# A change to a kernel

A Trainium2 kernel in raw Bass for eight cores. Each change is traced through the code before it is run; then its result is given, and at the end why.

## The inputs

From the reference program:

~~~python
kernel_name = 'mk_recurrent_d1_jaxref_1024_2bf1dd'
~~~

The reference program's inputs, by name, type and shape, before any split over the cores:

~~~text
L0_attn_u: float32 [8, 4096, 1024]
L0_attn_in_proj_w: float32 [4240, 1024]
L0_attn_conv_w: float32 [2176, 4]
L0_attn_conv_b: float32 [2176]
L0_attn_conv_w_bw: float32 [2176, 4]
L0_attn_conv_b_bw: float32 [2176]
L0_attn_dt_bias: float32 [16]
L0_attn_dt_bias_bw: float32 [16]
L0_attn_A_log: float32 [16]
L0_attn_A_b_log: float32 [16]
L0_attn_D: float32 [16]
L0_attn_D_b: float32 [16]
L0_attn_norm_w: float32 [2048]
L0_attn_out_proj_w: float32 [1024, 2048]
L0_ffn_weight: float32 [1024, 1024]
L0_ffn_bias: float32 [1024]
~~~

## The kernel

This version passes the check below. Parts that the changes do not touch are left out, as marked.

~~~python
import numpy as np
import ml_dtypes
from contextlib import ExitStack
import concourse.bass as bass
import concourse.mybir as mybir
from concourse.bass_utils import run_bass_kernel_spmd
F32 = mybir.dt.float32
BF16 = mybir.dt.bfloat16
FP8 = mybir.dt.float8e4
I32 = mybir.dt.int32
AF = mybir.ActivationFunctionType
ALU = mybir.AluOpType
BF = ml_dtypes.bfloat16
D = 1024
L = 4096
DIN = 2048
NH = 16
G = 256
NG = L // G
Q = 128
NC = L // Q
# ... lines 22 to 24 left out
ENGINES = ("pe", "act", "dve", "pool", "sp")
class Unit:
    def __init__(self, eng, steps, after, us, land, table, slot, turn, rank):
        self.eng, self.steps, self.after = eng, steps, after
        self.us, self.land, self.table, self.slot = us, land, table, slot
        self.turn, self.rank = turn, rank
        self.value = 0
        self.waits = []
        self.seen = {}
def flat(tokens):
    for t in tokens:
        if t is None:
            continue
        if isinstance(t, (list, tuple)):
            yield from flat(t)
        else:
            yield t
class Plan:
    def __init__(self):
        self.units = []
        self.turn = 0
        self.rank = None
    def put(self, eng, steps, after, us, table=None):
        if not isinstance(steps, list):
            steps = [steps]
        rank = self.turn if self.rank is None else self.rank
        land = 0.25 if eng == "pe" else 0.12
        self.units.append(Unit(eng, steps, sorted(set(flat(after))), us, land, table, None,
                               self.turn, rank))
        return len(self.units) - 1
    def dma(self, eng, slot, step, after, kb, us=0.5, rate=180.0, lat=None):
        land = lat or 2.0 + kb / rate
        rank = self.turn if self.rank is None else self.rank
        self.units.append(Unit(eng, [step], sorted(set(flat(after))), us, land, None, slot,
                               self.turn, rank))
        return len(self.units) - 1
# ... lines 61 to 76 left out
    def queues(self):
        n = len(self.units)
        left = [len(u.after) for u in self.units]
        nexts = [[] for _ in range(n)]
# ... lines 81 to 88 left out
        free = dict.fromkeys(ENGINES, 0.0)
        can = {e: [] for e in ENGINES}
        table = None
        phase = sorted(u.turn for u in self.units if u.table)
# ... lines 93 to 96 left out
        for _ in range(n):
            best = None
            for e in ENGINES:
                ready = can[e]
                if e == "act":
                    ready = [x for x in ready if not self.units[x[0]].table
                             or self.units[x[0]].turn <= phase[0]]
                if ready:
                    at = max(free[e], min(t for _, t in ready))
                    if best is None or at < best[0]:
# ... lines 107 to 109 left out
            def rank(x):
                return self.units[x[0]].rank, x[0]
            pick = min(now, key=rank)
# ... lines 113 to 115 left out
            cost = u.us
            self.settle(i, know[e], count)
            cost += (0.1 if e == "pe" else 0.06) * len(u.waits)
            if u.table is not None and u.table != table:
# ... lines 120 to 122 left out
            free[e] = at + cost
            done[i] = at + cost + u.land
            order[e].append(i)
            if e == "act" and u.table:
                phase.remove(u.turn)
# ... lines 128 to 132 left out
    def emit(self, eng, handle, sems, queue):
        units = [self.units[i] for i in queue]
        early = [[] for _ in units]
# ... lines 136 to 139 left out
        for n, u in enumerate(units):
# ... lines 141 to 143 left out
            for k, step in enumerate(u.steps):
                if k == len(u.steps) - (4 if u.us < 1.2 else 2):
# ... lines 146 to 149 left out
class Ring:
    def __init__(self, name, bufs):
        self.name, self.bufs = name, bufs
        self.free = [[] for _ in bufs]
        self.n = 0
    def take(self):
        i = self.n % len(self.bufs)
        self.n += 1
        return i, self.bufs[i], self.free[i]
    def give(self, i, tokens):
        self.free[i] = list(flat([tokens]))
    def all_free(self):
        return list(flat(self.free))
def pe_us(cols):
    return cols / 2300.0
def act_us(n):
    return 0.18 + n * 0.00083
# ... lines 167 to 174 left out
def build_consts():
    c = {}
    c["c_i128"] = np.eye(128, dtype=BF)
# ... lines 178 to 183 left out
    rh = np.zeros((2, 128, NH, 128), dtype=BF)
    for i in range(3):
        for h in range(NH):
# ... lines 187 to 190 left out
    c["c_rh"] = rh.reshape(2, 128, NH * 128)
# ... lines 192 to 206 left out
def record(nc, dr, A, PS):
    P = Plan()
    put, dma = P.put, P.dma
    ar = A("ar", [128, 8 * 2320 + 8 * 2048], BF16)
    WX = 0
# ... lines 212 to 214 left out
    i128 = A("i128", [128, 128], BF16)
# ... lines 216 to 218 left out
    ddiag = A("ddiag", [128, NH, 128], BF16)
    dvt = A("dvt", [128, NH], F32)
# ... lines 221 to 226 left out
    stats = A("stats", [128, NC, 4], F32)
    dtall = A("dtall", [128, NC, NH], F32)
    ub = [A(f"u{i}", [128, D], F32) for i in range(2)]
    bns = A("bns", [128, 2, 12], F32)
    xn = A("xn", [128, D], BF16)
    xt = [A(f"xt{i}", [128, 8, G], BF16) for i in range(2)]
    stg = [A(f"stg{i}", [128, 4, 264], BF16) for i in range(5)]
    sbc = [A(f"sbc{i}", [128, 1, 264], BF16) for i in range(2)]
    cvx = [A(f"cvx{i}", [128, 4, G], BF16) for i in range(2)]
    cvb = [A(f"cvb{i}", [128, 2, G], BF16) for i in range(2)]
    xtm = [A(f"xtm{i}", [128, NH, 2, 128], BF16) for i in range(2)]
# ... lines 238 to 244 stand in the diff
    stmp = A("stmp", [128, 1024], F32)
    yzb = [A(f"yz{i}", [128, DIN], BF16) for i in range(3)]
    sq = A("sq", [128, 1024], BF16)
    rhb = [A("rh", [128, DIN], BF16)]
    lts = [A(f"lts{i}", [128, 2, 2, 128], BF16) for i in range(2)]
    ltt = [A("ltt", [128, 2, 128], BF16)]
    spl = [A("spl", [128, 2, 2, 64], BF16)]
    cbm = [A(f"cbm{i}", [128, G], BF16) for i in range(2)]
# ... lines 253 to 261 left out
    ybb = A("yb", [128, DIN], BF16)
    ytb = A("yt", [128, DIN], BF16)
    xd2 = A("xd2", [128, DIN], BF16)
    xdn = xd2[:, 0:D]
    xdt = [xd2[:, D:DIN].rearrange("p (k t) -> p k t", k=8)]
# ... lines 267 to 274 left out
    CV = Ring("cv", [ps[:, 1024:2048]])
    SC = Ring("sc", [ps[:, 2048:3072], ps[:, 3072:4096]])
    U = Ring("u", ub)
    XT = Ring("xt", xt)
    STG = Ring("stg", stg)
    SBC = Ring("sbc", sbc)
    CVX = Ring("cvx", cvx)
    CVB = Ring("cvb", cvb)
    XTM = Ring("xtm", xtm)
    BTM = Ring("btm", btm)
    SZ = Ring("sz", szb)
    E = Ring("e", eb)
    GC = Ring("gc", gcb)
    GB = Ring("g", gb)
    BW = Ring("bw", bwb)
    ST = Ring("st", stt)
    YZ = Ring("yz", yzb[:2])
    UM = Ring("um", [yzb[2][:].bitcast(F32)])
# ... lines 293 to 296 left out
    CBM = Ring("cbm", cbm)
    DEC = Ring("dec", dec)
    SMS = Ring("sms", sm)
    W = Ring("w", wb)
    RR = Ring("rr", rr)
    QS = Ring("qs", qs)
    XDN = Ring("xdn", [xdn])
    XDT = Ring("xdt", xdt)
    XN = Ring("xn", [xn])
    SQ = Ring("sq", [sq])
    STMP = Ring("stmp", [stmp])
# ... lines 308 to 313 stand in the diff
            kw["bias"] = bias
        if scale is not None:
            kw["scale"] = scale
        if accum is not None:
            kw["accum_out"] = accum
        return lambda e: e.activation(out, in_, func, **kw)
    def tt(out, a, b, op):
        return lambda e: e.tensor_tensor(out, a, b, op=op)
    def ts(out, a, s1, op0, s2=None, op1=None):
        if op1 is None:
            return lambda e: e.tensor_scalar(out, a, s1, None, op0=op0)
        return lambda e: e.tensor_scalar(out, a, s1, s2, op0=op0, op1=op1)
    def stt_(out, a, s, b, op0, op1):
        return lambda e: e.scalar_tensor_tensor(out, a, s, b, op0=op0, op1=op1)
    def cp(out, a):
# ... lines 329 to 338 stand in the diff
    k_dtb = dma("sp", "k7", go(dbt[:], dr["dtb"][1]), [], 16, lat=12.0)
    k_tri = dma("sp", "k1", go(tri[:], dr["c_tri"][1]), [], 64, lat=14.0)
    k_onf = dma("sp", "k2", go(onesf[:], dr["c_onesf"]), [], 64, lat=16.0)
# ... lines 342 to 347 stand in the diff
    k_cst = [c0, c1, c2]
    epsb, oneb, tinyb = cst[:, 0:1], cst[:, 1:2], cst[:, 2:3]
    wxb = [ar[:, WX + b * 2048:WX + (b + 1) * 2048].rearrange("p (k m) -> p k m", k=8)
           for b in range(9)]
    wxb[8] = ar[:, WX + 8 * 2048:WX + 8 * 2048 + 1024].rearrange("p (k m) -> p k m", k=8)
# ... lines 353 to 365 stand in the diff
    for i in range(2):
# ... lines 367 to 374 stand in the diff
    tok = k_fb
    P.rank = 3
    for i in range(3):
        c_ = put("dve", cp(fbh[:, i, :], fbs[:]), [tok], 0.19)
        if i < 2:
            tok = put("dve", tt(fbs[:], fbs[:], fbh[:, i, :], ALU.subtract), [c_], 0.19)
    k_fbd = dma("sp", "k14", go(dr["fbd"].rearrange("i (p j) -> p i j", p=128), fbh[:]), [c_], 6)
    P.rank = None
# ... lines 383 to 391 left out
    def head_params(k_al, k_dv, after, after_dd):
        a = put("act", act(nega[:], nega[:], AF.Exp), [k_al, after], 0.3, table="exp")
        b = put("dve", ts(nega[:], nega[:], -1.0, ALU.mult), [a], 0.19)
        P.rank = P.turn + 1.5
        dd = put("dve", tt(
            ddiag[:], i128[:].unsqueeze(1).broadcast_to([128, NH, 128]),
            dvt[:].unsqueeze(2).broadcast_to([128, NH, 128]), ALU.mult),
# ... lines 399 to 411 stand in the diff
        a = put("dve", lambda e: e.bn_stats(bn[:, 0:6], u[:, 0:512]), [t_u], dve1(512))
        b = put("dve", lambda e: e.bn_stats(bn[:, 6:12], u[:, 512:1024]), [t_u], dve1(512))
        c = put("dve", lambda e: e.bn_aggr(stats[:, ci, 0:2], bn), [a, b], 0.21)
        d = put("act", act(stats[:, ci, 2:3], stats[:, ci, 1:2], AF.Ln, bias=epsb),
                [c, k_cst], 0.3, table="exp")
        f = put("act", act(stats[:, ci, 2:3], stats[:, ci, 2:3], AF.Exp, scale=-0.5), [d], 0.3,
                table="exp")
        xi, x, xfree = XN.take()
# ... lines 420 to 438 stand in the diff
    def decays(g, t_dt, par, prev):
        si, s, sfree = SMS.take()
        dts = dtall[:, 2 * g:2 * g + 2, :].rearrange("p c h -> p (c h)")
        x, nx, e1, l1, dt, ln, aa, b32, cums, cumt = [s[:, j, :] for j in range(10)]
        wx_ = e1
        v1 = put("dve", tt(x, dts, dbt[:], ALU.add), [t_dt, par["dtb"], sfree], 0.19)
        v2 = put("dve", stt_(nx, x, -1.0, x, ALU.mult, ALU.min), [v1], 0.19)
# ... lines 446 to 449 left out
        v4 = put("dve", tt(aa, dt, nega[:], ALU.mult), [v3, par["nega"]], 0.19)
        pi, pj, pfree = prev or CV.take()
        p1 = put("pe", [mm(pj[:, 512:544], tri[:], aa, True, True),
                        mm(pj[:, 544:576], onesf[:], aa, True, True)],
                 [v4, par["tri"], k_onf, pfree], 0.5)
        li, sp, lfree = SPL.take()
        wi, w, wfree = W.take()
        sview = sp
        v6 = put("dve", cp(s[:, 8:10, :].rearrange("p a b -> p (a b)"), pj[:, 512:576]), [p1], 0.22)
# ... lines 459 to 467 left out
        src, tmp, tok = s[:, 7:9, :], s[:, 0:2, :], [v5, v6]
        for i in range(3):
            dst = sview[:, :, :, i * 16:(i + 1) * 16].rearrange("p c q h -> p q c h")
            src4 = src.rearrange("p q (c h) -> p q c h", c=2)
            parts = put("dve", cp(dst, src4), [tok, lfree], 0.21)
            if i < 2:
                tok = put("dve", tt(tmp.rearrange("p q (c h) -> p q c h", c=2), src4, dst,
                                    ALU.subtract), [parts], 0.22)
                src = tmp
        SMS.give(si, [v4, parts, a4, a5])
        ji, lj, jfree = LTT.take()
        t1 = dma("sp", "ltt", go(lj[:], sp[:].rearrange("p c q f -> p (c q f)").rearrange(
            "p (m f) -> p m f", f=128), transpose=True), [parts, a5, jfree], 64, us=1.2,
            rate=100.0)
        SPL.give(li, [t1])
        ri, scr, rfree = SCR.take()
        t2 = dma("sp", f"scw{ri}", go(scr.rearrange("c r t -> r c t"), lj[64:128, :, :]),
                 [t1, rfree], 32, rate=27.0)
        ti, lt, tfree = LTS.take()
        t3 = put("dve", cp(lt[0:56, :, :, :],
# ... lines 488 to 491 left out
        trh = dma("sp", "rh", go(
            rh[48:56, :], scr.rearrange("c (i h) t -> (c i) (h t)", i=4)), [t2, hfree], 32,
            rate=20.0)
        gi, gt, gfree = GB.take()
        tg = [dma("sp", f"g{gi}{j}", go(
            gt[j * 64:(j + 1) * 64, :, :],
            scr[:, 48 + 8 * j:56 + 8 * j, :].rearrange("c a t -> c (a t)").unsqueeze(0)
            .broadcast_to([64, 2, 1024])), [t2, gfree], 256, rate=80.0) for j in range(2)]
# ... lines 500 to 506 stand in the diff
            self.z, self.par, self.anchor = z, par, anchor
            self.es, self.ds, self.ys, self.gates, self.sqs, self.ms = [], [], [], [], [], []
        def factors(self):
            c, dc, cg = self.c, self.dc, self.cg
            csl = slice(c * Q, (c + 1) * Q)
            _, gt, tg = dc["g"]
            g3 = gt[:, c, :].rearrange("p (a t) -> p a t", a=8)
            self.cf_i, self.cf, free = GC.take()
            self.v0 = put("dve", tt(
                self.cf[:].rearrange("p (a t) -> p a t", a=8), g3,
                cg["cvb"][:, 1, csl].unsqueeze(1).broadcast_to([128, 8, 128]), ALU.mult),
                [tg, cg["t_cvb"], free], dve2(1024))
            self.de_i, self.de, free = DEC.take()
            self.v0b = put("dve", cp(
                self.de[:].unsqueeze(2), g3[:, :, self.anchor:self.anchor + 1]),
                [tg, free], 0.19)
            self.bw_i, self.bw, free = BW.take()
            self.x0 = put("pool", tt(
                self.bw[:].rearrange("p (h n) -> p h n", h=NH),
                self.bg[:, c, 0:64].unsqueeze(1).broadcast_to([128, NH, 64]),
                dc["w"][:, c * 16:(c + 1) * 16].unsqueeze(2).broadcast_to([128, NH, 64]), ALU.mult),
                [cg["t_bt"], dc["t_w"], free], pool_us(1024))
            self.uses = [self.v0, self.v0b]
        def weights(self, hf):
            c, dc = self.c, self.dc
            _, rh, trh = dc["rh"]
            cb, a0 = self.cg["cb"]
            si, sp, sfree = SC.take()
            steps = []
            sp3 = sp.rearrange("p (h t) -> p h t", h=8)
            rh3 = rh[:].rearrange("p (h t) -> p h t", h=NH)
# ... lines 538 to 543 left out
            p1 = put("pe", steps, [dc["t_lt"], trh, sfree], pe_us(1024))
            self.ds.append(p1)
            ei, e, efree = E.take()
            a1 = put("act", act(e[:], sp, AF.Exp), [p1, efree], act_us(1024), table="exp")
            SC.give(si, [a1])
            e3 = e[:].rearrange("p (h t) -> p h t", h=8)
            v1 = put("dve", tt(e3, e3, cb[:, c * Q:(c + 1) * Q].unsqueeze(1)
                               .broadcast_to([128, 8, 128]), ALU.mult), [a1, a0], dve2(1024))
            v2 = put("dve", tt(e3, e3, ddiag[:, hf * 8:(hf + 1) * 8, :], ALU.add),
                     [v1, self.par["dd"]], dve2(1024))
            self.ms.append(v1)
            self.es.append((ei, e, v2))
        def outputs(self, hf):
            c, xg = self.c, self.xg
            if not hf:
                self.yz_i, self.yz, self.yz_free = YZ.take()
                self.rr_i, self.rr, self.rr_free = RR.take()
                self.st = state["buf"], state["tok"], state["i"]
            yz, rr_, st = self.yz, self.rr, self.st[0]
            z, t_z = self.z
            si, sp, sfree = SC.take()
# ... lines 565 to 572 left out
            p2 = put("pe", steps, [t_e, self.cg["t_x"], sfree], 0.46)
# ... lines 574 to 584 left out
            half = slice(hf * 1024, (hf + 1) * 1024)
            ov = yz[:, half].rearrange("p (a j q) -> p j a q", a=4, j=2)
            zv = z[:, half].rearrange("p (a j q) -> p j a q", a=4, j=2)
            pv = sp.rearrange("p (j a q) -> p j a q", j=2, a=4)
            v3 = put("dve", tt(ov, pv, zv, ALU.mult), [p3, t_z, self.yz_free], dve1(1024))
            SC.give(si, [v3])
            self.gates.append(v3)
            qi, sqb, qfree = SQ.take()
            a3 = put("act", act(sqb[:], yz[:, half], AF.Square, scale=DIN ** -0.5,
                                accum=rr_[:, hf:hf + 1]),
                     [v3, qfree, self.rr_free], act_us(1024) + 0.2)
            SQ.give(qi, [a3])
            self.sqs.append(a3)
        def carry(self):
            c = self.c
            GC.give(self.cf_i, self.ys)
            st, t_st, st_i = self.st
            si, sp, sfree = SC.take()
# ... lines 603 to 609 left out
            self.p4 = put("pe", steps, [self.x0, self.cg["t_x"], sfree], 0.44)
            BW.give(self.bw_i, [self.p4])
            ti, tmp, tfree = STMP.take()
# ... lines 613 to 618 left out
            ni, st2, nfree = ST.take()
            v5 = put("dve", tt(st2[:], sp, tmp[:], ALU.add), [self.p4, x1, nfree], dve1(1024))
            STMP.give(ti, [v5])
            SC.give(si, [v5])
            ST.give(st_i, [self.ys, x1])
            state["i"], state["buf"], state["tok"] = ni, st2, v5
        def norm(self):
# ... lines 626 to 632 left out
            for _ in range(3):
# ... lines 634 to 636 left out
            self.tok = put("dve", ts(yz[:], yz[:], y, ALU.mult), [n, self.sqs], dve4(2048))
            RR.give(self.rr_i, [self.tok])
    def scan_pair(a, b):
# ... lines 640 to 643 left out
        a.outputs(0)
        b.weights(1)
        a.outputs(1)
        a.carry()
        a.norm()
        b.factors()
        b.outputs(0)
# ... lines 651 to 657 stand in the diff
        order = list(range(4))
        bi, bbuf, t_b = bc
        def taps(src, t, n, toks, dst, dtoks):
            ci, banks, cfree = CV.take()
            steps = []
            for i in range(0, n, 2):
                for k in range(4):
                    o = 3 - k if dirn else k + 1
                    for j in range(2):
                        for r in range(2):
                            m = r if j == 0 else 1 - r
                            at = j * 512 + i // 2 * G
                            f, w = (r, i + j) if n == 4 else (j, 0)
                            steps.append(mm(banks[m * 64:(m + 1) * 64, at:at + G],
                                            cd[f * 64:(f + 1) * 64, (t + i + j) * 4 + k, :],
                                            src[f * 64:(f + 1) * 64, w, o:o + G],
                                            k == 0, k == 3))
            p = put("pe", steps, [toks, par["cd"][t // 3], par["cd"][(t + n - 1) // 3], cfree],
                    pe_us(n * 2 * G))
            ev = []
            for j in range(n):
                at = j % 2 * 512 + j // 2 * G
                ev.append(put("act", act(dst[:, j, :], banks[:, at:at + G], AF.Silu,
                                         bias=cbt[:, t + j:t + j + 1]), [p, dtoks, par["cb"]],
                              act_us(G) + 0.09, table="silu"))
            CV.give(ci, ev)
            return p, ev
        vi, vb, vfree = CVB.take()
# ... lines 686 to 692 stand in the diff
        for q in order:
            qbuf, t_q = quarters[q]
# ... lines 695 to 700 stand in the diff
                transpose=True), [ev, xfree], 256, us=1.2, rate=100.0)
            CVX.give(vxi, [t])
            t_x.append(t)
            q_used.append(pq)
        pi, pj, pfree = PJ.take()
        p0 = put("pe", [mm(pj[:, c * Q:(c + 1) * Q], vb[:, 0, c * Q:(c + 1) * Q],
                           vb[:, 1, c * Q:(c + 1) * Q], True, True) for c in range(2)],
                 [toks, pfree], pe_us(300))
        mi, cb, mfree = CBM.take()
        a0 = put("act", act(cb[:], pj[:, 0:G], AF.Copy, scale=0.5), [p0, mfree], act_us(G))
        PJ.give(pi, [a0])
# ... lines 712 to 728 stand in the diff
        h = dma("sp", f"xd{di}", go(d[:], x[:].rearrange("p (k f) -> p k f", k=8),
                                   transpose=True), [t, dfree], 256, us=1.2, rate=100.0)
        XDN.give(i, [h])
        s = dma("sp", f"xds{di}", go(dr["wf"][m], d[:]), [h], 256)
        XDT.give(di, [s])
        wf_stores.append(s)
    v8r = Ring("v8", [v8])
    def quantize(src, toks, ci):
        qi, q, qfree = QS.take()
        mx, sc, s64 = [q[:, j, :] for j in range(3)]
        rq = mx
        s3 = src[:].rearrange("p (b f) -> p b f", b=32)
        a = put("dve", lambda e: e.tensor_reduce(mx.unsqueeze(2), s3, axis=mybir.AxisListType.X,
                                                 op=ALU.max, apply_absolute_value=True),
                [toks, qfree], dve1(1024))
        if ci is None:
            b = put("dve", ts(sc, mx, 1.0 / 7.5, ALU.mult, 1e-30, ALU.max), [a], 0.19)
        else:
            b0 = put("dve", ts(sc, mx, stats[:, ci, 2:3], ALU.mult), [a], 0.19)
            b = put("dve", ts(sc, sc, 1.0 / 7.5, ALU.mult, 1e-30, ALU.max), [b0], 0.19)
        c = put("dve", lambda e: e.reciprocal(rq, sc), [b], 0.35)
        if ci is None:
            d = put("dve", ts(rq, rq, 2.0 ** -6, ALU.mult), [c], 0.19)
        else:
            d = put("dve", ts(rq, rq, stats[:, ci, 2:3], ALU.mult, 2.0 ** -6, ALU.mult), [c], 0.19)
# ... lines 754 to 759 left out
        xi, x, xfree = XDN.take()
        h = put("pool", tt(x[:].rearrange("p (b f) -> p b f", b=32),
                           v[:].rearrange("p (b f) -> p b f", b=32),
                           s64.unsqueeze(2).broadcast_to([128, 32, 32]), ALU.mult),
                [g, f, xfree], pool_us(1024))
        v8r.give(vi, [h])
        QS.give(qi, [h])
# ... lines 767 to 772 stand in the diff
        last_a["ln"] = [x[1] for x in hs]
        return {"xt": (xi, xt_, [x[0] for x in hs], []), "um": [x[2] for x in hs],
                "xd": []}
    def a_decays(g, fr):
        xi, xt_, t_xt, xt_use = fr["xt"]
        cv = CV.take()
        di, dp, dfree = cv
        steps = []
        for c in range(2):
            for k in range(8):
                steps.append(mm(dp[:, c * 16:(c + 1) * 16], xt_[:, k, c * Q:(c + 1) * Q],
                                wdt[:, k, :], k == 0, k == 7))
        p = put("pe", steps, [t_xt, k_wdt, dfree], 16 * 0.026)
        xt_use.append(p)
        t_dt = put("dve", cp(dtall[:, 2 * g:2 * g + 2, :].rearrange("p c h -> p (c h)"),
                             dp[:, 0:32]), [p], 0.19)
        fr["dc"] = decays(g, t_dt, t_par, cv)
    def a_front(g, fr):
        xi, xt_, t_xt, xt_use = fr["xt"]
        si, sb_, sfree = SBC.take()
        pi, pj, pfree = PJ.take()
        steps = [mm(pj[:, 0:G], wxb[8][:, k, :], xt_[:, k, :], k == 0, k == 7) for k in range(8)]
        p = put("pe", steps, [t_xt, k_wx[8], pfree], pe_us(8 * G))
        xt_use.append(p)
        t_sb = put("act", act(sb_[:, 0, 0:G], pj[:, 0:G], AF.Copy), [p, sfree], act_us(G))
        PJ.give(pi, [t_sb])
        if g == NG - 1:
            t_h = put("pool", lambda e: e.memset(sb_[:, :, G:G + 3], 0.0), [sfree], 0.2)
        else:
            hi, nb, nt, keep = halo["bc"]
            t_h = put("pool", cp(sb_[:, :, G:G + 3], nb[:, :, 0:3]), [nt, sfree], 0.2)
            SBC.give(hi, [keep, t_h])
        sp_bc = dma("sp", f"sbs{si}", go(dr["sp_bc"][:, g * G:(g + 1) * G], sb_[:, 0, 0:G]),
                    [t_sb], 64)
# ... lines 807 to 813 stand in the diff
                pi, pj, pfree = PJ.take()
                steps = []
                for j in range(2):
                    for k in range(8):
                        steps.append(mm(pj[:, j * G:(j + 1) * G],
                                        wxb[b][:, k, j * 128:(j + 1) * 128], xt_[:, k, :],
                                        k == 0, k == 7))
                p = put("pe", steps, [t_xt, k_wx[b], pfree], pe_us(16 * G))
                xt_use.append(p)
                a = put("act", act(qb[:, 2 * i:2 * i + 2, 0:G],
                                   pj.rearrange("p (j t) -> p j t", j=2), AF.Copy), [p, qfree],
                        act_us(512))
                PJ.give(pi, [a])
                evs.append(a)
# ... lines 828 to 841 stand in the diff
        spill[g] = {"x": sp_x, "bc": sp_bc, "z": {}, "y": {}, "xd": fr["xd"]}
# ... lines 843 to 849 stand in the diff
        last_a["cd"] = cg["q_used"], cg["bc_used"], cg["t_cvb"]
        fr.update(xm=xm, bm=bm, cg=cg)
    def a_z(g, fr, c):
        xi, xt_, t_xt, xt_use = fr["xt"]
        zi, z, zfree = SZ.take()
        evs = []
        for nq in range(4):
            pi, pj, pfree = PJ.take()
            steps = [mm(pj, xt_[:, k, c * Q:(c + 1) * Q], wzb[nq][:, k, :], k == 0, k == 7)
                     for k in range(8)]
            p = put("pe", steps, [t_xt[1 - c], k_wz[nq], pfree], pe_us(8 * 512))
            xt_use.append(p)
            a = put("act", act(z[:, nq * 512:(nq + 1) * 512], pj, AF.Silu), [p, zfree],
                    act_us(512), table="silu")
            PJ.give(pi, [a])
            evs.append(a)
        s = dma("sp", f"szs{zi}", go(dr["sp_z"][2 * g + c], z[:]), [evs], 512)
        spill[g]["z"][c] = s
        fr["z"][c] = (zi, z, evs, s)
        if c == 0:
            XT.give(xi, xt_use)
        last_a["wz"] = list(xt_use)
    def free_group(fr, scans):
        dc, cg, xm, bm = fr["dc"], fr["cg"], fr["xm"], fr["bm"]
        XTM.give(xm[0], [[s_.p4, s_.ys] for s_ in scans])
        BTM.give(bm[0], [s_.x0 for s_ in scans])
        CVB.give(cg["cvb_i"], [[s_.ys for s_ in scans], cg["t_bt"], cg["t_cb"]])
        CBM.give(cg["cb_i"], [s_.ms for s_ in scans])
        LTS.give(dc["lt_i"], [s_.ds for s_ in scans])
        W.give(dc["w_i"], [s_.x0 for s_ in scans])
        RH.give(dc["rh"][0], [s_.ds for s_ in scans])
        GB.give(dc["g"][0], [s_.uses for s_ in scans])
    def a_scan(g, fr):
        scans = [Scan(c, fr["dc"], fr["cg"], fr["xm"][1], fr["bm"][1], fr["z"][c][1:3], t_par, 0)
                 for c in (1, 0)]
        scan_pair(*scans)
        for sc in scans:
            zi, z, evs, s = fr["z"][sc.c]
            SZ.give(zi, [sc.gates, s])
            t = dma("sp", f"sys{sc.yz_i}", go(dr["sp_y"][2 * g + sc.c], sc.yz[:]), [sc.tok], 512)
            YZ.give(sc.yz_i, [t])
            spill[g]["y"][sc.c] = t
        return scans
    def a_ffn_inputs(g, fr):
# ... lines 894 to 902 stand in the diff
    a_conv(NG - 1, fr[NG - 1])
    P.turn = 0
    fr[NG - 2] = a_norm(NG - 2)
# ... lines 906 to 914 stand in the diff
        scans = a_scan(g, fr[g])
        free_group(fr[g], scans)
        dc = fr[g]["dc"]
        last_a["scan"] = scans
        if g:
            P.rank = P.turn - 0.5
            a_decays(g - 1, fr[g - 1])
            P.rank = None
            if g < NG - 1:
                a_front(g - 1, fr[g - 1])
        if g > 1:
            fr[g - 2] = a_norm(g - 2)
        P.turn = 2 * i + 1
# ... lines 928 to 947 stand in the diff
    YZ.n = 2 * NG
    old = last_a["wx"]
    done_dt = [dc["t_w"], dc["t_lt"]]
    k_cw2 = dma("sp", "k5", go(cwt[:], dr["cw"][0]), [t_cd], 36)
    k_cb2 = dma("sp", "k6", go(cbt[:], dr["cb"][0]), [last_a["cd"], t_par["cb"], CV.all_free()], 9)
    k_dtb2 = dma("sp", "k7", go(dbt[:], dr["dtb"][0]), [done_dt], 16)
    k_al2 = dma("sp", "k8", go(nega[:], dr["alog"][0]), [done_dt], 16)
    k_dv2 = dma("sp", "k9", go(dvt[:], dr["dvec"][0]), [t_dd], 8)
    k_tri2 = dma("sp", "k1", go(tri[:], dr["c_tri"][0]), [done_dt], 64)
    k_rh2 = dma("sp", "k110", go(rhb[0][56:128, :], dr["c_rh"][0, 56:128, :]), [RH.free], 288)
    RH.free = [[k_rh2]]
# ... lines 959 to 964 left out
    t_par = {"cd": t_cd2, "cb": k_cb2, "dtb": k_dtb2, "nega": t_nega2, "dd": t_dd2,
# ... lines 966 to 975 left out
    for r in (YT, YB, GF):
        for i in range(len(r.bufs)):
            r.free[i] = [last_a["wx"]]
    XD = Ring("xdl", [xt[i // 2][:].rearrange("p k t -> p (k t)")[
        :, i % 2 * 1024:(i % 2 + 1) * 1024].rearrange("p (k t) -> p k t", k=8) for i in range(4)])
    XD.free = [XT.free[i // 2] for i in range(4)]
    ost.append(ar[:, gf_o + 2048:gf_o + 3072].bitcast(F32))
    OS = Ring("ost", ost)
    OS.free[1] = [last_a["wx"]]
    U.bufs.append(xd2[:].bitcast(F32))
    U.free.append(list(flat([XDN.free[0], XDT.free[0]])))
    U.n = 0
    outs = []
    def ffn_chunk(ci):
        di, xd_, dfree = XD.take()
        h = dma("sp", f"xdl{di}", go(xd_, dr["sp_xd"][ci]),
                [dfree, spill[ci // 2]["xd"][1 - ci % 2]], 256)
        gi, gf, gfree = GF.take()
        evs, ps_ = [], []
        for nh in range(2):
# ... lines 996 to 1001 left out
            a = put("act", act(gf[:, nh * 512:(nh + 1) * 512], pj, AF.Silu), [p, gfree],
                    act_us(512), table="silu")
            PJ.give(pi, [a])
            evs.append(a)
        XD.give(di, ps_)
        return {"g": (gi, gf, evs)}
    def b_front(g):
        t0 = g * G
        lo = 3 if g == 0 else 0
        si, sb_, sfree = SBC.take()
        t_sb = dma("sp", f"sbl{si}", go(sb_[:, 0, 1 + lo:G + 4],
                                       dr["sp_bc"][:, t0 - 3 + lo:t0 + G]),
                   [sfree, spill[g]["bc"], spill[max(g - 1, 0)]["bc"]], 64)
        tb = [t_sb]
        if g == 0:
            tb.append(put("pool", lambda e: e.memset(sb_[:, :, 0:4], 0.0), [sfree], 0.2))
        bc = (si, sb_, tb)
        quarters, qi_ = [], []
        for q in range(4):
            qi, qb, qfree = STG.take()
            t = dma("sp", f"sxl{qi}", go(qb[:, :, 1 + lo:G + 4],
                                        dr["sp_x"][:, q * 4:(q + 1) * 4, t0 - 3 + lo:t0 + G]),
                    [qfree, spill[g]["x"][q], spill[max(g - 1, 0)]["x"][q]], 256)
            tq = [t]
            if g == 0:
                tq.append(put("pool", lambda e, qb=qb: e.memset(qb[:, :, 0:4], 0.0), [qfree], 0.2))
            quarters.append((qb, tq))
            qi_.append(qi)
        xm, bm = XTM.take(), BTM.take()
        cg = conv_group(0, t_par, quarters, bc, xm, bm)
        for q in range(4):
            STG.give(qi_[q], [cg["q_used"][q]])
        SBC.give(si, [cg["bc_used"]])
        return {"xm": xm, "bm": bm, "cg": cg, "loads": [t_sb, [t[0] for _, t in quarters]]}
    def b_scan(g, fr):
        scans = []
        for c in range(2):
# ... lines 1039 to 1041 left out
            sc = Scan(c, fr["dc"], fr["cg"], fr["xm"][1], fr["bm"][1], (z, [t_z]), t_par, Q - 1)
            sc.z_i = zi
            scans.append(sc)
        scan_pair(*scans)
        for sc in scans:
            SZ.give(sc.z_i, [sc.gates])
        return scans
    def b_sum(g, scans):
        for sc in scans:
# ... lines 1051 to 1054 left out
            v = put("dve", tt(yz[:], yz[:], yb, ALU.add), [sc.tok, t_yb], dve2(2048))
            YB.give(bi, [v])
            yi, yt, yfree = YT.take()
            t_yt = dma("sp", f"yt{yi}", go(yt, yz[:].rearrange("p (k f) -> p k f", k=16),
                                          transpose=True), [v, yfree], 512, us=2.4, rate=150.0)
            YZ.give(sc.yz_i, [t_yt])
            sc.yt = yi, yt, t_yt
    def b_out(g, sc, ff, c):
        ci = 2 * g + c
        yi, yt, t_yt = sc.yt
        ui, u, ufree = U.take()
        t_u = dma("sp", f"u{ui}", go(u[:], dr["u"][ci * Q:(ci + 1) * Q, :]), [ufree], 512)
        gi, gf, t_g = ff["g"]
        us_, mu, pp = [], [], []
        for nh in range(2):
# ... lines 1070 to 1081 left out
            v = put("pool", tt(u[:, hs_], u[:, hs_], o[:, 0:512], ALU.add), [m, t_u],
# ... lines 1083 to 1085 left out
        t_o = dma("sp", f"os{ui}", go(dr["out"][ci * Q:(ci + 1) * Q, :], u[:]), us_, 512)
        YT.give(yi, pp)
        U.give(ui, [t_o])
# ... lines 1089 to 1091 left out
    PO.free, PF.free = [PJ.free[0]], [PJ.free[1]]
    PJ.bufs, PJ.free, PJ.n = PF.bufs, PF.free, 0
    base = P.turn
    P.rank = base - 0.5
    dcs = {0: decays(0, None, t_par, None)}
    P.rank = None
    P.turn = base + 1
# ... lines 1099 to 1102 left out
    for b in range(4):
        k_wo.append(dma("sp", f"wol{b}", go(
            wov[:, b * 4:(b + 1) * 4, :], dr["wob"][:, b * 4:(b + 1) * 4, :]),
            [last_a["wz"], wo_casts, front["loads"], k_wo[b - 1:b]], 1024, lat=6.5))
        for k in range(b * 4, b * 4 + 4):
            w_ = wov[:, k, :]
            if k % 2:
                t_wo.append(put("act", act(w_, w_, AF.Copy, scale=nwt[:, k:k + 1]),
                                [k_wo[b], k_nw], act_us(1024)))
# ... lines 1112 to 1115 left out
    for g in range(NG):
        P.turn = base + 2 * g + 2
        front["dc"] = dcs[g]
        scans = b_scan(g, front)
        free_group(front, scans)
        if g < NG - 1:
            P.rank = P.turn - 0.5
            dcs[g + 1] = decays(g + 1, None, t_par, None)
            P.rank = None
# ... lines 1125 to 1127 left out
        b_sum(g, scans)
        old_scans = scans
        P.turn += 1
        if g < NG - 1:
            front = b_front(g + 1)
        ffs = [ffn_chunk(2 * g + c) for c in range(2)]
    for c in range(2):
        b_out(NG - 1, old_scans[c], ffs[c], c)
    return P
def build_nc():
    nc = bass.Bass("TRN2", target_bir_lowering=False, dynamic_dma_scratch_size=8192)
    dr = {}
    def dram(name, shape, dt, kind):
        dr[name] = nc.dram_tensor(name, shape, dt, kind=kind).ap()
    for name, shape in [("u", [L, D]), ("wx", [8, 128, 8, 256]), ("wbc", [128, 8, 128]), ("wdt", [128, 8, 16]),
                        ("wz", [4, 128, 8, 512]), ("wo", [128, 16, D]), ("fwt", [D, D]),
# ... lines 1144 to 1148 left out
    for name, shape in [("c_i128", [128, 128]), ("c_ii", [128, 64]),
                        ("c_rh", [2, 128, DIN]), ("c_lt", [128, 2, 2, 128]),
                        ("c_spl", [128, 2, 2, 64]), ("c_on3", [128, 128])]:
        dram(name, shape, BF16, "ExternalInput")
    dram("out", [L, D], F32, "ExternalOutput")
    for name, shape in [("sp_x", [128, NH, L]), ("sp_bc", [128, L]), ("sp_z", [NC, 128, DIN]),
                        ("sp_y", [NC, 128, DIN]), ("scr", [3, 2, 64, 128]),
# ... lines 1156 to 1158 left out
    def A(name, shape, dt):
        return nc.sbuf_tensor(name, shape, dt).__enter__()
# ... lines 1161 to 1165 left out
    with ExitStack() as st:
# ... lines 1167 to 1169 left out
        def _(eng):
            plan.emit("sp", eng, sems, order["sp"])
# ... lines 1172 to 1174 left out
        def _(eng):
            plan.emit("act", eng, sems, order["act"])
        @block.vector
        def _(eng):
            plan.emit("dve", eng, sems, order["dve"])
        @block.tensor
        def _(eng):
            plan.emit("pe", eng, sems, order["pe"])
        @block.gpsimd
        def _(eng):
# ... lines 1185 to 1235 left out
~~~

## The check

Each version is built for the chip and then run in the instruction-level simulator with its race detector on. The run must end, and the outputs must be finite and agree with the reference within bounds. A version can fail by a data race, a semaphore race, a deadlock, NaN or inf, wrong values, a read of memory that it has not written, or a refusal by the build. The simulator fills memory that was never written with NaN and refuses most reads of bytes that still belong to an earlier tile.

## Change 1, to the kernel above

~~~diff
--- before.py
+++ after.py
@@ -238,7 +238,8 @@
     btm = [A(f"btm{i}", [128, 2, 128], BF16) for i in range(2)]
     szb = [A(f"sz{i}", [128, DIN], BF16) for i in range(2)]
     eb = [A(f"e{i}", [128, 1024], BF16) for i in range(4)]
-    gcb = [A(f"gc{i}", [128, 1024], BF16) for i in range(2)]
+    gc2 = A("gc", [128, DIN], BF16)
+    gcb = [gc2[:, i * 1024:(i + 1) * 1024] for i in range(2)]
     gb = [A("g", [128, 2, 1024], BF16)]
     bwb = [A(f"bw{i}", [128, 1024], BF16) for i in range(2)]
     stt = [A(f"st{i}", [128, 1024], BF16) for i in range(2)]
@@ -308,6 +309,8 @@
     SCR = Ring("scr", [dr["scr"][i] for i in range(3)])
     def mm(out, lhsT, rhs, start, stop):
         return lambda e: e.matmul(out, lhsT, rhs, start=start, stop=stop)
+    def tr(out, in_, start, stop):
+        return lambda e: e.matmul(out, in_, i128[:], start=start, stop=stop, is_transpose=True)
     def act(out, in_, func, bias=None, scale=None, accum=None):
         kw = {}
         if bias is not None:
@@ -329,10 +332,25 @@
         return lambda e: e.tensor_copy(out, a)
     def go(out, in_, **kw):
         return lambda e: e.dma_start(out=out, in_=in_, **kw)
+    state = {}
+    def start_state():
+        i, buf, free = ST.take()
+        t = put("pool", lambda e: e.memset(buf[:], 0.0), [free], 1.0)
+        state["i"], state["buf"], state["tok"] = i, buf, t
+    def turned(src, n, dst, toks, dfree):
+        si, sp, sfree = SC.take()
+        tp = sp.bitcast(BF16)[:, 0:n * 128]
+        p = put("pe", [tr(tp[:, k * 128:(k + 1) * 128], src[:, k * 128:(k + 1) * 128], k == 0,
+                          k == n - 1) for k in range(n)], [toks, k_i, sfree], 0.07 * n)
+        a = put("act", act(dst, tp.rearrange("p (k t) -> p k t", k=n), AF.Copy), [p, dfree],
+                act_us(n * 128))
+        SC.give(si, [a])
+        return p, a
     t_u0 = []
     for i in range(2):
         t_u0.append(dma("sp", f"u{i}", go(ub[i][:], dr["u"][L - (i + 1) * Q:L - i * Q, :]), [], 512,
-                        lat=6.0 + 2 * i))
+                        lat=5.0 + 2 * i))
+    k_i = dma("sp", "k4", go(i128[:], dr["c_i128"]), [], 32, lat=6.5)
     k_ii = dma("sp", "k0", go(ii[:], dr["c_ii"]), [], 16, lat=8.0)
     k_cw = dma("sp", "k5", go(cwt[:], dr["cw"][1]), [], 36, lat=9.0)
     k_al = dma("sp", "k8", go(nega[:], dr["alog"][1]), [], 16, lat=10.0)
@@ -342,6 +360,10 @@
     k_cb = dma("sp", "k6", go(cbt[:], dr["cb"][1]), [], 9, lat=18.0)
     k_spl = dma("sp", "k12", go(spl[0][:], dr["c_spl"]), [], 128, lat=20.0)
     SPL.free = [[k_spl]]
+    for i in range(2, 4):
+        t_u0.append(dma("sp", f"uy{i}", go(yzb[i - 2][:].bitcast(F32),
+                                          dr["u"][L - (i + 1) * Q:L - i * Q, :]), [], 512,
+                        lat=8.0 + 2 * i))
     c0 = put("dve", lambda e: e.memset(cst[:, 0:1], EPS), [], 0.1)
     c1 = put("dve", lambda e: e.memset(cst[:, 1:2], 1.0), [], 0.1)
     c2 = put("dve", lambda e: e.memset(cst[:, 2:3], TINY), [], 0.1)
@@ -353,13 +375,13 @@
     wdt = ar[:, WX + 9 * 2048:WX + 9 * 2048 + 128].rearrange("p (k m) -> p k m", k=8)
     wzb = [ar[:, WZ + b * 4096:WZ + (b + 1) * 4096].rearrange("p (k m) -> p k m", k=8)
            for b in range(4)]
+    start_state()
     k_wdt = dma("pool", "wdt", go(wdt, dr["wdt"]), [], 64, us=1.0, lat=8.0)
     k_wx = [None] * 9
     for n, b in enumerate((8, 0, 1, 2, 3, 4, 5, 6, 7)):
-        k_wx[b] = dma("pool", f"wx{b}", go(wxb[b], dr["wx"][b] if b < 8 else dr["wbc"]), [t_u0[0]],
-                      1024, us=0.6,
-                      lat=4.0 + 3.4 * n)
-    k_i = dma("sp", "k4", go(i128[:], dr["c_i128"]), [k_wx[2]], 32, lat=6.0)
+        k_wx[b] = dma("pool", f"wx{b}", go(wxb[b], dr["wx"][b] if b < 8 else dr["wbc"],
+                                           max_dma_last_dim=4096), [], 1024, us=0.8,
+                      lat=8.0 + 3.5 * n)
     k_dv = dma("sp", "k9", go(dvt[:], dr["dvec"][1]), [k_wx[2]], 8, lat=7.0)
     k_rh = dma("sp", "k110", go(rhb[0][:], dr["c_rh"][1]), [k_wx[4]], 512, lat=9.0)
     RH.free = [[k_rh]]
@@ -367,8 +389,8 @@
         LTS.free[i] = [dma("sp", f"k16{i}", go(lts[i][:], dr["c_lt"]), [k_wx[4]], 128, lat=9.0)]
     k_wz = []
     for b in range(4):
-        k_wz.append(dma("pool", f"wz{b}", go(wzb[b], dr["wz"][b]), [k_wx[7 - 2 * (b == 0)], k_wz[b - 1:b]],
-                        2048, us=0.6, lat=9.5))
+        k_wz.append(dma("pool", f"wz{b}", go(wzb[b], dr["wz"][b], max_dma_last_dim=4096), [], 2048,
+                        us=0.8, lat=42.0 + 7.0 * b))
     k_on3 = dma("sp", "k3", go(on3[:], dr["c_on3"]), [k_wz[3]], 32)
     k_nw = dma("sp", "k10", go(nwt[:], dr["normw"]), [k_wz[3]], 8)
     k_fb = dma("sp", "k13", go(fbs[:], dr["fb"].rearrange("o (p j) -> (o p) j", p=128)), [k_wz[3]], 4)
@@ -399,13 +421,18 @@
             [k_i, k_dv, after_dd], dve1(2048))
         P.rank = None
         return b, dd
+    P.rank = 0.05
     t_cd = conv_weights(k_cw, [])
+    P.rank = None
     t_nega, t_dd = head_params(k_al, k_dv, [], [])
     t_par = {"cd": t_cd, "cb": k_cb, "dtb": k_dtb, "nega": t_nega, "dd": t_dd, "tri": k_tri}
     def layer_norm(ci, xt_i, xt_buf, xt_free):
-        ui, u, ufree = U.take()
-        if ci >= NC - 2:
+        first = ci >= NC - 4
+        ring = YZ if NC - 4 <= ci < NC - 2 else U
+        ui, u, ufree = ring.take()
+        if first:
             t_u = t_u0[NC - 1 - ci]
+            u = u[:].bitcast(F32)
         else:
             t_u = dma("sp", f"u{ui}", go(u[:], dr["u"][ci * Q:(ci + 1) * Q, :]), [ufree], 512)
         bn = bns[:, ui, :]
@@ -420,19 +447,27 @@
         g = put("dve", ts(x[:], u[:], stats[:, ci, 0:1], ALU.subtract, stats[:, ci, 2:3],
                           ALU.mult), [f, xfree], 0.8)
         half = ci % 2
+        if first:
+            p, h = turned(x, 8, xt_buf[:, :, half * Q:(half + 1) * Q], [g], xt_free)
+            XN.give(xi, [p])
+            return h, f, (ci, ring, ui, u, g, c, f)
         h = dma("sp", f"xt{xt_i}{half}", go(
             xt_buf[:, :, half * Q:(half + 1) * Q], x[:].rearrange("p (k f) -> p k f", k=8),
             transpose=True), [g, xt_free], 256, us=1.2, rate=100.0)
         XN.give(xi, [h])
-        return h, f, (ci, ui, u, g, c, f)
-    def ffn_input(ci, ui, u, t_x, t_m, t_r):
+        return h, f, (ci, ring, ui, u, g, c, f)
+    def ffn_input(ci, ring, ui, u, t_x, t_m, t_r):
         k = put("pool", ts(u[:], u[:], stats[:, ci, 0:1], ALU.subtract), [t_m, t_x], pool_us(700))
         x, i, t_v, t = quantize(u, [k, t_r], ci)
-        U.give(ui, [t_v])
+        ring.give(ui, [t_v])
         di, d, dfree = XDT.take()
-        h = dma("sp", f"xd{di}", go(d[:], x[:].rearrange("p (k f) -> p k f", k=8),
-                                   transpose=True), [t, dfree], 256, us=1.2, rate=100.0)
-        XDN.give(i, [h])
+        if ci >= NC - 4:
+            p, h = turned(x, 8, d[:], [t], dfree)
+            XDN.give(i, [p])
+        else:
+            h = dma("sp", f"xd{di}", go(d[:], x[:].rearrange("p (k f) -> p k f", k=8),
+                                       transpose=True), [t, dfree], 256, us=1.2, rate=100.0)
+            XDN.give(i, [h])
         s = dma("sp", f"xds{di}", go(dr["sp_xd"][ci], d[:]), [h], 256)
         XDT.give(di, [s])
         return s
@@ -500,7 +535,6 @@
         SCR.give(ri, [trh, tg])
         return {"lt": lt, "t_lt": t3, "lt_i": ti, "w": w, "w_i": wi, "t_w": a4, "t_scr": t2,
                 "rh": (hi, rh, trh), "g": (gi, gt, tg)}
-    state = {}
     class Scan:
         def __init__(self, c, dc, cg, xm, bm, z, par, anchor):
             self.c, self.dc, self.cg, self.xg, self.bg = c, dc, cg, xm, bm
@@ -651,7 +685,7 @@
         b.outputs(1)
         b.carry()
         b.norm()
-    def conv_group(dirn, par, quarters, bc, xm, bm):
+    def conv_group(dirn, par, quarters, bc, xm, bm, by_pe=False):
         out = []
         xi, xbuf, xfree = xm
         t_x = []
@@ -686,7 +720,9 @@
         p, toks = taps(bbuf, 16, 2, t_b, vb, vfree)
         used = [p]
         bmi, bmb, bmfree = bm
-        t_bt = dma("sp", f"btm{bmi}", go(bmb[:], vb[:, 0, :].rearrange("p (c f) -> p c f", c=2),
+        if by_pe:
+            _, t_bt = turned(vb[:, 0, :], 2, bmb[:], [toks[0]], bmfree)
+        t_bt = t_bt if by_pe else dma("sp", f"btm{bmi}", go(bmb[:], vb[:, 0, :].rearrange("p (c f) -> p c f", c=2),
                                         transpose=True), [toks[0], bmfree], 64, us=1.2)
         bc_used = list(used)
         q_used = []
@@ -695,6 +731,14 @@
             vxi, vx, vxfree = CVX.take()
             p, ev = taps(qbuf, q * 4, 4, t_q, vx, vxfree)
             pq = [p]
+            if by_pe:
+                pt, t = turned(vx[:].rearrange("p i t -> p (i t)"), 8,
+                               xbuf[:, q * 4:(q + 1) * 4, :, :].rearrange("p h c f -> p (h c) f"),
+                               [ev], xfree)
+                CVX.give(vxi, [pt])
+                t_x.append(t)
+                q_used.append(pq)
+                continue
             t = dma("sp", f"xtm{xi}{q}", go(
                 xbuf[:, q * 4:(q + 1) * 4, :, :].rearrange("p h c f -> p (h c) f"),
                 vx[:].rearrange("p i t -> p (i t)").rearrange("p (m f) -> p m f", f=128),
@@ -712,17 +756,12 @@
         return {"cvb": vb, "cvb_i": vi, "t_cvb": toks, "t_x": t_x, "t_bt": t_bt,
                 "cb": (cb, a0), "cb_i": mi, "t_cb": p0,
                 "q_used": q_used, "bc_used": bc_used}
-    def start_state():
-        i, buf, free = ST.take()
-        t = put("pool", lambda e: e.memset(buf[:], 0.0), [free], 1.0)
-        state["i"], state["buf"], state["tok"] = i, buf, t
-    start_state()
     spill = {}
     wf_stores = []
     last_a = {}
     def ffn_weight_tile(m):
         mi, u, mfree = UM.take()
-        t_u = dma("sp", "um", go(u, dr["fwt"][m * Q:(m + 1) * Q, :]), [mfree], 512)
+        t_u = dma("sp", "um", go(u, dr["fwt"][m * Q:(m + 1) * Q, :]), [mfree, k_wz], 512)
         x, i, t_v, t = quantize(u, [t_u], None)
         UM.give(mi, [t_v])
         di, d, dfree = XDT.take()
@@ -767,6 +806,15 @@
         return x, xi, g, h
     wo_casts = []
     halo = {}
+    class Borrowed:
+        def __init__(self, view, *rings):
+            self.view, self.rings = view[:, 0:4 * 264].rearrange("p (i t) -> p i t", i=4), rings
+        def take(self):
+            return 0, self.view, []
+        def give(self, i, tokens):
+            for ring in self.rings:
+                ring.free = [list(flat([f, tokens])) for f in ring.free]
+    extra = [STG, Borrowed(yzb[2], UM), Borrowed(stmp[:].bitcast(BF16), STMP), Borrowed(gc2, GC)]
     def a_norm(g):
         xi, xt_, xfree = XT.take()
         hs = [layer_norm(2 * g + c, xi, xt_, xfree) for c in (1, 0)]
@@ -807,7 +855,8 @@
         bc = (si, sb_, [t_sb, t_h])
         quarters, q_keep, sp_x = [], [], []
         for q in range(4):
-            qi, qb, qfree = STG.take()
+            ring = extra[q] if g == NG - 2 else STG
+            qi, qb, qfree = ring.take()
             evs = []
             for i in range(2):
                 b = q * 2 + i
@@ -828,14 +877,14 @@
             if g == NG - 1:
                 t_h = put("pool", lambda e, qb=qb: e.memset(qb[:, :, G:G + 3], 0.0), [qfree], 0.2)
             else:
-                hqi, hb, ht, hk = halo[q]
+                (hring, hqi), hb, ht, hk = halo[q]
                 t_h = put("pool", cp(qb[:, :, G:G + 3], hb[:, :, 0:3]), [ht, qfree], 0.2)
-                STG.give(hqi, [hk, t_h])
-            s = dma("sp", f"sxs{qi}", go(dr["sp_x"][:, q * 4:(q + 1) * 4, g * G:(g + 1) * G],
+                hring.give(hqi, [hk, t_h])
+            s = dma("sp", f"sxs{qi if ring is STG else 4 + q}", go(dr["sp_x"][:, q * 4:(q + 1) * 4, g * G:(g + 1) * G],
                                          qb[:, :, 0:G]), [evs], 256)
             quarters.append((qb, [evs, t_h]))
             q_keep.append((qi, s))
-            halo[q] = (qi, qb, evs, None)
+            halo[q] = ((ring, qi), qb, evs, None)
             sp_x.append(s)
         halo["bc"] = (si, sb_, t_sb, None)
         last_a["wx"] = list(xt_use)
@@ -843,7 +892,7 @@
         fr.update(quarters=quarters, bc=bc, q_keep=q_keep, z={})
     def a_conv(g, fr):
         xm, bm = XTM.take(), BTM.take()
-        cg = conv_group(1, t_par, fr["quarters"], fr["bc"], xm, bm)
+        cg = conv_group(1, t_par, fr["quarters"], fr["bc"], xm, bm, by_pe=g == NG - 1)
         for q in range(4):
             halo[q] = halo[q][:3] + ([cg["q_used"][q], fr["q_keep"][q][1]],)
         halo["bc"] = halo["bc"][:3] + ([cg["bc_used"], spill[g]["bc"]],)
@@ -894,9 +943,6 @@
         for x in fr["um"]:
             fr["xd"].append(ffn_input(*x))
     fr = {NG - 1: a_norm(NG - 1)}
-    P.turn = 1
-    a_ffn_inputs(NG - 1, fr[NG - 1])
-    P.turn = 0
     a_decays(NG - 1, fr[NG - 1])
     a_front(NG - 1, fr[NG - 1])
     P.turn = 1
@@ -906,9 +952,13 @@
     P.turn, P.rank = 2, 0.5
     a_front(NG - 2, fr[NG - 2])
     P.turn, P.rank = 1, None
+    a_ffn_inputs(NG - 1, fr[NG - 1])
     for c in (1, 0):
         a_z(NG - 1, fr[NG - 1], c)
+    P.rank = 1.2
+    a_conv(NG - 2, fr[NG - 2])
     a_ffn_inputs(NG - 2, fr[NG - 2])
+    P.rank = None
     for g in range(NG - 1, -1, -1):
         i = NG - g
         P.turn = 2 * i
@@ -928,20 +978,21 @@
         if g > 1:
             a_ffn_inputs(g - 2, fr[g - 2])
         if g:
-            a_conv(g - 1, fr[g - 1])
+            if g < NG - 1:
+                a_conv(g - 1, fr[g - 1])
             for c in (1, 0):
                 a_z(g - 1, fr[g - 1], c)
         if 2 <= i <= 9:
             ffn_weight_tile(i - 2)
-        if g == NG - 4:
-            for b in range(4):
-                wo_casts.append(dma("pool", f"wo{b}", go(dr["wob"][:, b * 4:(b + 1) * 4, :],
-                                                         dr["wo"][:, b * 4:(b + 1) * 4, :]),
-                                    [k_wz, scans[0].p4, wo_casts[b - 1:b]], 2048, us=1.0,
-                                    rate=130.0))
+        if i in (4, 7, 10, 13):
+            b = (i - 4) // 3
+            wo_casts.append(dma("pool", f"wo{b}", go(dr["wob"][:, b * 4:(b + 1) * 4, :],
+                                                     dr["wo"][:, b * 4:(b + 1) * 4, :],
+                                                     max_dma_last_dim=4096),
+                                [scans[0].p4], 2048, us=1.0, rate=130.0))
     P.turn = 2 * NG
     for q in range(4):
-        STG.give(halo[q][0], [halo[q][3]])
+        STG.give(halo[q][0][1], [halo[q][3]])
     SBC.give(halo["bc"][0], [halo["bc"][3]])
     YZ.bufs.append(yzb[2])
     YZ.free.append(UM.free[0])
~~~

### Trace

1. The diff, in order.
- `gcb`: two tensors become halves of one `gc2` [128, 2048] BF16, the same bytes in total.
- `tr` and `turned`: PE transposes into an SC slot viewed as BF16, with an ACT copy out. `start_state` moves earlier.
- `t_u0`: two more loads, into `yzb[0]` and `yzb[1]` viewed as F32. `k_i` is loaded at once.
- Weight loads `wx` and `wz` lose their waits and gain `max_dma_last_dim`.
- `layer_norm` and `ffn_input`: the first four chunks use `turned`; chunks NC-3 and NC-4 take from YZ.
- `conv_group`: `by_pe` for group NG-1.
- `ffn_weight_tile` waits on `k_wz`.
- `Borrowed` and `extra`: group NG-2 stages its quarters 1, 2, 3 in `yzb[2]`, `stmp` and `gc2`. Halo entries carry their ring.
- Top level: `a_conv(NG - 2)` and the ffn inputs move before the loop. The `wo` casts spread over i = 4, 7, 10, 13.

2. `turned`: is the PSUM operand legal? `sp` is 1024 F32 columns, two banks. As BF16, `n * 128` = 1024 columns is 2 KiB, exactly the first bank. All slices are full 128-column blocks, so every pair is an aligned word, and these 2-byte transposes do not accumulate, by the Trainium skill's PSUM page. Only k = 0 has `start`, and no later block adds onto an earlier one. ACT reads after `p`, and `SC.give(si, [a])` frees the slot. The identity is covered by `k_i` in the wait list. This closes.

3. Do the shapes and layout match the DMA transposes? Block k gives `tp[f, k*128+t] = src[t, k*128+f]`, and `dst` is [128, 8, 128] for `xt_buf`, `d` and the xbuf quarter (4 heads by 2 chunks). For `bmb`, n = 2 over 256 columns gives [128, 2, 128]. `p` is the last read of the source, and it is what XN, XDN and CVX receive. These match.

4. Chunks in YZ: `a_norm(NG-1)` takes U 0 and 1 for chunks 31 and 30. `a_norm(NG-2)` takes YZ 0 and 1 for chunks 29 and 28. `t_u0[NC - 1 - ci]` gives entries 2 and 3, loaded into `yzb[0]` and `yzb[1]`, so the buffers agree. The seven-field tuple matches `ffn_input(ci, ring, ui, u, t_x, t_m, t_r)`. The scan's first `YZ.take` has n = 2, slot 0, and it comes after `ring.give(ui, [t_v])` because `a_ffn_inputs(NG - 2, ...)` is recorded before the loop. `YZ.n = 2 * NG` resets the counter for the second phase.

5. Does `bns[:, ui, :]` now collide? Chunks 31 and 29 both use index 0, with no token from chunk 31's `c` to chunk 29's `a`. Chunk 31's `g` waits on `f`, which waits on `d` and so on `c`. Its input has estimate 5.0 against 12.0 for chunk 29, which is also issued later on SP, and ties go to the lower unit number. With `g` ahead of that `a` in the DVE queue, the ACT wait covers `c`. The estimated order makes this safe.

6. `Borrowed`: `take` returns `0, self.view, []`. The view is `view[:, 0:4 * 264]`, 1056 of 2048 BF16 columns, so it fits all three buffers. At `a_front(NG-2)` no unit has yet used `yzb[2]`, `stmp` or `gc2`, so empty tokens are right on entry. The question is what holds later users of UM, STMP and GC away until the borrow ends.

7. The borrow's readers for q = 3 in `gc2` are three. The first is the store `s = dma("sp", f"sxs{qi if ring is STG else 4 + q}", ...)`, slot sxs7, reading `qb[:, :, 0:G]`. The second is the matmuls of `taps(qbuf, q * 4, 4, ...)` in `a_conv(NG-2)`. The third is the halo copy `cp(qb[:, :, G:G + 3], hb[:, :, 0:3])` in `a_front(NG-3)`. The only release is `hring.give(hqi, [hk, t_h])`, which runs inside that same `a_front(NG-3)`.

8. The loop by hand, NG = 16. First trip, g = 15: `scans = a_scan(15, ...)`, then `a_decays(14)`. `if g < NG - 1` is false, so no `a_front` is called, then `a_norm(13)`. Second trip, g = 14: `a_scan(14, ...)` first, and only then `a_front(13)`, which calls `hring.give`. So two whole scan pairs are recorded before GC and STMP learn of the borrow.

9. In trip g = 15, `factors` does `self.cf_i, self.cf, free = GC.take()`. This returns slot 0, `gc2[:, 0:1024]`, with `free` empty. Its writer `self.v0` waits on `[tg, cg["t_cvb"], free]`: broadcasts of `dc["g"]` for group 15 and the conv of group 15. Neither descends from the store sxs7, from group 14's taps, or from the halo copy. Chunk 14's-group staging sits at columns 0 to 1055, so `v0` overwrites nearly all of it. The second `factors` takes slot 1, which overlaps columns 1024 to 1055.

10. Could the order come from elsewhere? Engine waits might cover PE's taps by count, but the store is a DMA on its own slot. Its token `s` goes to `q_keep`, `hk` and `spill`; those reach another unit's wait list only after `hring.give`, or in the second phase. No earlier DVE unit, nor anything DVE waits on, names `s`. Issue on the same SP queue is by itself no proof either: the Trainium skill's DMA page says completion is not FIFO per issuing engine. The store's read and DVE's write are therefore unordered. No token orders the halo copy on Pool (turn 4) and `v0` on DVE (turn 2) either, and the copy reads columns 0 to 2 of each 264-column row, all inside slot 0.

11. `stmp` has the same gap. `carry` does `ti, tmp, tfree = STMP.take()` in `a_scan(15)`, with no token from the q = 2 store, taps or halo copy. The lines that write `tmp` are left out, but `v5` reads it, so something fills it. UM differs: `ffn_weight_tile(0)` runs at i = 2 after `a_front(13)`, so `mfree` holds the tokens. That one closes.

12. Remaining places. Slots sxs5 to sxs7 and uy2, uy3 are new names, each used once. `STG.give(halo[q][0][1], ...)` at the end sees STG entries, since group 0 uses STG. Four `wo` casts arise from i = 4, 7, 10, 13, each behind `scans[0].p4`. Whether the builder accepts `max_dma_last_dim`, the Trainium skill does not say. No wait cycle appears: the borrowed takes wait on nothing.

13. Ranking. The missing order on `gc2` (and probably `stmp`) holds in every schedule, because no wait carries it. Wrong halo values would follow only if `v0` really lands before the Pool copy or the taps. A race detector would be expected to report first: the DVE write of `cf` against the store, or the Pool halo read, of group 14's staged quarter. The forecast is a data race.

Verdict before the run: it fails with a data race (chance of passing: 10 in 100).

### Result

The version failed with a data race.

~~~text
RaceCondition: Single-core race (core 0)
WRITE(stmp) without proper synchronization with prior op WRITE(stmp) which is Pool instruction #34, but this WRITE is only synchronized with Pool instructions through #30.
Prior Instruction I-22607 :  PL TensorCopy out=[dt.bfloat16@stmp_set+256:[[2048, 128], [264, 4], [1, 3]]] in=[dt.bfloat16@stg2_set:[[1056, 128], [264, 4], [1, 3]]]  update:S[s_pool]++1
Current Instruction I-22609 :  PL TensorTensor out=[dt.float32@stmp_set:[[1024, 128], [1, 1024]]] in=[dt.bfloat16@st0_set:[[1024, 128], [1, 1024]], dt.float32@dec0_set:[[8, 128], [1, 8], [0, 128]]] op=AluOpType.mult  update:S[s_pool]++1
~~~

## Trying a fix

Step 11 found it: `carry` of group 15 rewrites `stmp` unaware of the q = 2 borrow. The message's earlier write is that quarter's own halo copy from `stg2`, Pool #34 against #30. `gc2` is exposed alike. Both need their release recorded before `a_scan(15)`; saving the halos early supplies it.

~~~diff
--- before.py
+++ after.py
@@ -807,4 +807,5 @@
     wo_casts = []
     halo = {}
+    early = {}
     class Borrowed:
         def __init__(self, view, *rings):
@@ -857,5 +858,8 @@
         for q in range(4):
             ring = extra[q] if g == NG - 2 else STG
-            qi, qb, qfree = ring.take()
+            if g == NG - 3:
+                qi, qb, qfree, t_h = early[q]
+            else:
+                qi, qb, qfree = ring.take()
             evs = []
             for i in range(2):
@@ -877,5 +881,5 @@
             if g == NG - 1:
                 t_h = put("pool", lambda e, qb=qb: e.memset(qb[:, :, G:G + 3], 0.0), [qfree], 0.2)
-            else:
+            elif g != NG - 3:
                 (hring, hqi), hb, ht, hk = halo[q]
                 t_h = put("pool", cp(qb[:, :, G:G + 3], hb[:, :, 0:3]), [ht, qfree], 0.2)
@@ -896,4 +900,10 @@
         for q in range(4):
             halo[q] = halo[q][:3] + ([cg["q_used"][q], fr["q_keep"][q][1]],)
+            if g == NG - 2:
+                (hring, hqi), hb, ht, hk = halo[q]
+                qi, qb, qfree = STG.take()
+                t_h = put("pool", cp(qb[:, :, G:G + 3], hb[:, :, 0:3]), [ht, qfree], 0.2)
+                hring.give(hqi, [hk, t_h])
+                early[q] = qi, qb, qfree, t_h
         halo["bc"] = halo["bc"][:3] + ([cg["bc_used"], spill[g]["bc"]],)
         last_a["cd"] = cg["q_used"], cg["bc_used"], cg["t_cvb"]
~~~

The takes of GC and STMP in `a_scan(15)` now return the store, the taps and the halo copy of each borrowed quarter, and the taps follow the halo write. Group 13 still gets STG slots 0 to 3, whose releases `a_front(14)` has recorded, and every new wait points backward. The changed schedule may expose a race that the first one hid, such as the `bns` reuse, which rests on estimated order. Passing is likelier than not. Chance of passing: 72 in 100.

The patched version passed the check.

The run confirms that the early halo copies cure the fault for the check; the patched version was not run on a chip. The forecast's "of each borrowed quarter" is too wide: STMP gets the tokens of q = 2, GC those of q = 3. Group 15's uses of both now wait for the borrow to end. The `gc2` part was not tested alone; the `bns` reuse keeps its estimated order.

## Why change 1 failed

The deciding rule is in the code: a ring orders a new user of a buffer only through the tokens in its `free` list when `take` is recorded. The borrow's `give` came too late in recording order, so `tfree` was empty, and sharing the Pool queue did not satisfy the detector. The lent `stmp` was also read by the store and the taps, and `tfree` held no token of these either; no run reported those pairs. Before the change STMP alone used `stmp`, and halo copies wrote only STG and SBC buffers.

On a chip. This kernel was not run on a chip.

The trace in hindsight. Steps 7, 8 and 11 decided it.

Step 13 is false in "the DVE write of `cf` against the store, or the Pool halo read": the reported pair is two Pool writes to `stmp`. Step 1 is false that the ffn inputs "move before the loop": both `a_ffn_inputs` calls already stood before it, and only the one for group NG-1 is moved, to a later place there. Step 7 lists only readers of the borrow; the pair needed the halo copy that writes into it. Step 11's "something fills it" rested on left-out lines; the message shows a Pool TensorTensor. Step 12's open question about `max_dma_last_dim` is settled: the builder accepted it, since both versions ran.

Columns 1056, slots sxs5 to sxs7 and turns 4 and 2 recount correctly. Step 5 rested on estimated order. The `gc2` gap was not reported by a run.

To carry over, for the check. When a buffer is lent outside its ring, check that the owning ring receives the borrower's tokens before its next `take` in recording order, and list the borrower's writes as well as its reads, including those on the same engine as the next user.
